# Moving the first bf16 piece of the table rows from the Vector engine to the Scalar engine's PSUM evacuation, with a retuned early share of the er spreading

A Trainium2 kernel in raw Bass, reviewed for correctness before it was run.

## The reference

~~~python
import numpy as np
import jax
import jax.numpy as jnp
def _softmax(x, axis=-1):
    return jax.nn.softmax(x, axis=axis)
def _gelu(x):
    return jax.nn.gelu(x, approximate=True)
def _silu(x):
    return jax.nn.silu(x)
def _sigmoid(x):
    return jax.nn.sigmoid(x)
def _layernorm(x, axis=-1, eps=1e-05):
    m = jnp.mean(x, axis=axis, keepdims=True)
    v = jnp.var(x, axis=axis, keepdims=True)
    return (x - m) / jnp.sqrt(v + eps)
def _scatter_add(tgt, idx, src, axis=0):
    return tgt.at[idx].add(src)
def _segment_sum(src, seg, n):
    return jax.ops.segment_sum(src, seg, n)
kernel_name = 'mk_gnn_resnorm_d2_gnn_r32_75f28a'
def setup_inputs(seed: int=0):
    np.random.seed(seed)
    _w = jnp.asarray
    def _rec_inputs():
        import jax
        import jax.numpy as jnp
        _gk = jax.random.key(seed)
        x = -0.0003713 + 1 * jax.random.normal(jax.random.fold_in(_gk, 1), (3125, 128), jnp.float32)
        src = jax.random.randint(jax.random.fold_in(_gk, 2), (100000,), 0, 3125, jnp.int32)
        dst = jax.random.randint(jax.random.fold_in(_gk, 3), (100000,), 0, 3125, jnp.int32)
        _o = jnp.argsort(dst, stable=True)
        src = src[_o]
        dst = dst[_o]
        edge_type_16 = jax.random.randint(jax.random.fold_in(_gk, 12), (100000,), 0, 16, jnp.int32)
        edge_weight = jax.random.uniform(jax.random.fold_in(_gk, 13), (100000,), jnp.float32, 0.0, 0.999998)
        return (x, src, dst, edge_type_16, edge_weight)
    x, src, dst, edge_type_16, edge_weight = _rec_inputs()
    def _L0_gnn_setup():
        import jax, jax.numpy as jnp
        import numpy as np
        LN_EPS = 1e-05
        N_NODES = 3125
        N_EDGES = 50000
        IN_FEATS = 128
        OUT_FEATS = 128
        key = jax.random.key(seed)
        k1, k2, k3, k4, k5 = jax.random.split(key, 5)
        feature = jax.random.normal(k1, (N_NODES, IN_FEATS), dtype=jnp.float32)
        src = jax.random.randint(k2, (N_EDGES,), 0, N_NODES, dtype=jnp.int32)
        dst = jax.random.randint(k3, (N_EDGES,), 0, N_NODES, dtype=jnp.int32)
        W = jax.random.normal(k4, (OUT_FEATS, IN_FEATS), dtype=jnp.float32) * (1.0 / np.sqrt(IN_FEATS))
        b = jax.random.normal(k5, (OUT_FEATS,), dtype=jnp.float32) * 0.01
        gamma = jnp.ones((IN_FEATS,), dtype=jnp.float32)
        beta = jnp.zeros((IN_FEATS,), dtype=jnp.float32)
        return {'feature': feature, 'src': src, 'dst': dst, 'W': W, 'b': b, 'gamma': gamma, 'beta': beta}
    _L0_gnn_all = _L0_gnn_setup()
    _L0_gnn_in = {k: v for k, v in _L0_gnn_all.items() if k in ('W', 'b', 'gamma', 'beta')}
    del _L0_gnn_all
    def _L1_gnn_setup():
        import jax, jax.numpy as jnp
        import numpy as np
        N, E, D, R, H, L = (30000, 15000, 128, 16, 4, 3)
        DH = D // H
        key = jax.random.key(seed)
        ks = jax.random.split(key, 16)
        s = 1.0 / np.sqrt(D)
        return {'feat': jax.random.normal(ks[0], (N, D), jnp.float32), 'src': jax.random.randint(ks[1], (E,), 0, N, jnp.int32), 'dst': jax.random.randint(ks[2], (E,), 0, N, jnp.int32), 'etype': jax.random.randint(ks[3], (E,), 0, R, jnp.int32), 'temporal_weight': jax.random.uniform(ks[4], (E,), jnp.float32), 'W_rel': jax.random.normal(ks[5], (L, R, D, D), jnp.float32) * s, 'b_rel': jnp.zeros((L, D), jnp.float32), 'W_loop': jax.random.normal(ks[6], (L, D, D), jnp.float32) * s, 'W_gat': jax.random.normal(ks[7], (L, D, D), jnp.float32) * s, 'attn_l': jax.random.normal(ks[8], (L, H, DH), jnp.float32) * s, 'attn_r': jax.random.normal(ks[9], (L, H, DH), jnp.float32) * s, 'b_gat': jnp.zeros((L, D), jnp.float32), 'W_fuse': jax.random.normal(ks[10], (2 * D, D), jnp.float32) * (1.0 / np.sqrt(2 * D)), 'b_fuse': jnp.zeros((D,), jnp.float32), 'W_gate': jax.random.normal(ks[11], (D + 1, D), jnp.float32) * s, 'b_gate': jnp.zeros((D,), jnp.float32)}
    _L1_gnn_all = _L1_gnn_setup()
    _L1_gnn_in = {k: v for k, v in _L1_gnn_all.items() if k in ('W_rel', 'b_rel', 'W_loop', 'W_gat', 'attn_l', 'attn_r', 'b_gat', 'W_fuse', 'b_fuse', 'W_gate', 'b_gate')}
    del _L1_gnn_all
    return {'x': x, 'src': src, 'dst': dst, 'edge_type_16': edge_type_16, 'edge_weight': edge_weight, 'L0_gnn_W': _L0_gnn_in['W'], 'L0_gnn_b': _L0_gnn_in['b'], 'L0_gnn_gamma': _L0_gnn_in['gamma'], 'L0_gnn_beta': _L0_gnn_in['beta'], 'L1_gnn_W_rel': _L1_gnn_in['W_rel'], 'L1_gnn_b_rel': _L1_gnn_in['b_rel'], 'L1_gnn_W_loop': _L1_gnn_in['W_loop'], 'L1_gnn_W_gat': _L1_gnn_in['W_gat'], 'L1_gnn_attn_l': _L1_gnn_in['attn_l'], 'L1_gnn_attn_r': _L1_gnn_in['attn_r'], 'L1_gnn_b_gat': _L1_gnn_in['b_gat'], 'L1_gnn_W_fuse': _L1_gnn_in['W_fuse'], 'L1_gnn_b_fuse': _L1_gnn_in['b_fuse'], 'L1_gnn_W_gate': _L1_gnn_in['W_gate'], 'L1_gnn_b_gate': _L1_gnn_in['b_gate']}
def reference(x, src, dst, edge_type_16, edge_weight, L0_gnn_W, L0_gnn_b, L0_gnn_gamma, L0_gnn_beta, L1_gnn_W_rel, L1_gnn_b_rel, L1_gnn_W_loop, L1_gnn_W_gat, L1_gnn_attn_l, L1_gnn_attn_r, L1_gnn_b_gat, L1_gnn_W_fuse, L1_gnn_b_fuse, L1_gnn_W_gate, L1_gnn_b_gate):
    import jax
    import jax.numpy as jnp
    def _L0_gnn_ref(feature, src, dst, W, b, gamma, beta):
        import jax, jax.numpy as jnp
        import numpy as np
        LN_EPS = 1e-05
        N_NODES = 3125
        N_EDGES = 50000
        IN_FEATS = 128
        OUT_FEATS = 128
        n_nodes = feature.shape[0]
        h = jax.ops.segment_sum(feature[src], dst, num_segments=n_nodes)
        mu = jnp.mean(h, axis=-1, keepdims=True)
        var = jnp.var(h, axis=-1, keepdims=True)
        h = (h - mu) * jax.lax.rsqrt(var + LN_EPS) * gamma + beta
        return h @ W.T + b
    def _L1_gnn_ref(feat, src, dst, etype, temporal_weight, W_rel, b_rel, W_loop, W_gat, attn_l, attn_r, b_gat, W_fuse, b_fuse, W_gate, b_gate):
        import jax, jax.numpy as jnp
        import numpy as np
        N, E, D, R, H, L = (30000, 15000, 128, 16, 4, 3)
        DH = D // H
        n = feat.shape[0]
        h = feat
        tw_mean = jnp.mean(temporal_weight)
        for l in range(L):
            ht = jnp.einsum('nd,rdo->nro', h, W_rel[l])
            msg = ht[src, etype]
            h_rel = jax.ops.segment_sum(msg, dst, num_segments=n)
            h_rel = h_rel + h @ W_loop[l] + b_rel[l]
            z = (h @ W_gat[l]).reshape(n, H, DH)
            el = jnp.sum(z * attn_l[l], axis=-1)
            er = jnp.sum(z * attn_r[l], axis=-1)
            e = jax.nn.leaky_relu(el[src] + er[dst], 0.2)
            m = jax.ops.segment_max(e, dst, num_segments=n)
            ex = jnp.exp(e - m[dst])
            denom = jax.ops.segment_sum(ex, dst, num_segments=n)
            alpha = ex / denom[dst]
            h_gat = jax.ops.segment_sum(alpha[:, :, None] * z[src], dst, num_segments=n)
            h_gat = h_gat.reshape(n, D) + b_gat[l]
            hc = jnp.concatenate([h_rel, h_gat], axis=1) @ W_fuse + b_fuse
            if l == 0:
                avg = jnp.full((n, 1), tw_mean, dtype=hc.dtype)
                gate = jax.nn.sigmoid(jnp.concatenate([hc, avg], axis=1) @ W_gate + b_gate)
                hc = hc * gate
            h = jax.nn.relu(hc)
        return h
    x = _layernorm(x + _L0_gnn_ref(x, src, dst, L0_gnn_W, L0_gnn_b, L0_gnn_gamma, L0_gnn_beta), axis=-1)
    x = _layernorm(x + _L1_gnn_ref(x, src, dst, edge_type_16, edge_weight, L1_gnn_W_rel, L1_gnn_b_rel, L1_gnn_W_loop, L1_gnn_W_gat, L1_gnn_attn_l, L1_gnn_attn_r, L1_gnn_b_gat, L1_gnn_W_fuse, L1_gnn_b_fuse, L1_gnn_W_gate, L1_gnn_b_gate), axis=-1)
    return x
_drawn_inputs = setup_inputs
def setup_inputs(seed=0):
    import zlib
    import numpy as np
    out = dict(_drawn_inputs(seed))
    spreads = {'L0_gnn_gamma': (1.0, 0.2),
     'L0_gnn_beta': (0.0, 0.1),
     'L1_gnn_b_rel': (0.0, 0.302),
     'L1_gnn_b_gat': (0.0, 0.295),
     'L1_gnn_b_fuse': (0.0, 0.1),
     'L1_gnn_b_gate': (0.0, 0.399)}
    factors = {'edge_weight': 8.0, 'L0_gnn_b': 3.423, 'L1_gnn_attn_r': 3.077}
    for name, (base, spread) in spreads.items():
        noise = np.random.default_rng([zlib.crc32(name.encode()), seed]).standard_normal(out[name].shape)
        drawn = base * np.exp(spread * noise) if base else spread * noise
        out[name] = jnp.asarray(drawn.astype(out[name].dtype))
    for name, factor in factors.items():
        out[name] = (out[name] * factor).astype(out[name].dtype)
    return out
~~~

## The kernel before

This version passed the check below.

Parts that the change does not touch are left out, as marked.

~~~python
import numpy as np
import concourse.bass as bass
from concourse import mybir
from contextlib import ExitStack
F32 = mybir.dt.float32
I32 = mybir.dt.int32
BF16 = mybir.dt.bfloat16
F16 = mybir.dt.float16
ALU = mybir.AluOpType
ACT = mybir.ActivationFunctionType
AX = mybir.AxisListType.X
D = 128
N = 3125
E = 100000
R = 16
H = 4
DH = D // H
L = 3
P = 125
TILES = E // P
KT = 4
PASSES = TILES // KT
NP = 5
TS = NP * KT
RING = (0, 1, 2, 0, 1)
SUPERS = PASSES // NP
W = 20
RC = R * W
HC = H * W
CH = 500
CHUNKS = -(-N // CH)
NPAD = CHUNKS * CH
CT = CH // P
CH2 = CT * D
PARTS = 3
SPLIT = D + H
ROW = SPLIT + PARTS * D // 2
SLOTS = TS // CT
LOOPED = (CHUNKS - 1) // 2 * 2
ER_EARLY = 3
LOOPED_ROWS = SLOTS // 2 * 2
SR = 100
SC = E // SR
SK = SC // P
HK = SK // 2
NR = -(-N // W)
FAR = 1.0e30
NONE = -1.0e28
WIDE = 60.0
WEIGHT_LOADS = 13 + 2 * L
EMPTY = 1.0e-37
OUT_PARTS = ((0, 8), (8, 16), (16, N // P))
EPS = 1e-5
SLOPE = 0.2
def spread(ap, dim, n):
    ap = ap.unsqueeze(dim)
    shape = list(ap.shape)
    shape[dim] = n
    return ap.broadcast_to(shape)
def chunks(engine, looped):
    with engine.Fori(0, looped // 2) as two:
        for b in range(2):
            yield engine.snap(two * 2 + b), CT, b
    for c in range(looped, CHUNKS):
        yield c, min(CT, N // P - c * CT), c % 2
def build(nc, x, src, dst, etype, eweight, w0, b0, gamma, beta, wrel, brel, wloop, wgat,
          attnl, attnr, bgat, wfuse, bfuse, wgate, bgate, out, tables, x1_dram, most_dram):
    ctx = ExitStack()
    with ctx:
        def sb(name, shape, dt=F32):
            return ctx.enter_context(nc.sbuf_tensor(name, shape, dt))
        def psum(name, shape):
            return ctx.enter_context(nc.psum_tensor(name, shape, F32))
        def sem(name):
            return ctx.enter_context(nc.semaphore(name))
        ident = sb("ident", [128, 128])
        ones = sb("ones", [128, 128])
        mean_w = sb("mean_w", [128, 128])
        iota = sb("iota", [128, 160])
        pidx_i = sb("pidx_i", [128, 1], I32)
        pidx = sb("pidx", [128, 1])
        eps = sb("eps", [128, 1])
        wrel_sb = sb("wrel_sb", [128, R, D])
        wloop_sb = sb("wloop_sb", [128, L, D])
        wgat_sb = sb("wgat_sb", [128, L, D])
        wfuse_sb = sb("wfuse_sb", [128, 2, D])
        wgate_sb = sb("wgate_sb", [128, D])
        w0t = sb("w0t", [128, D])
        cols = sb("cols", [128, 8 + 2 * L])
        GAMMA, BETA, BFUSE, BGATE, WTW, GB, TW = range(7)
        BREL, BGAT = 8, 8 + L
        centre = sb("centre", [128, 2, D])
        row_w = sb("row_w", [128, SPLIT])
        wl = sb("wl", [128, L, H])
        wr = sb("wr", [128, L, H])
        wr_b = sb("wr_b", [128, H, P])
        dst_t = sb("dst_t", [P, TILES])
        ety_t = sb("ety_t", [P, TILES])
        src_t = sb("src_t", [P, TILES + TS], I32)
        gmin0 = sb("gmin0", [P, PASSES])
        gbase = sb("gbase", [P, PASSES])
        base_i = sb("base_i", [P, SUPERS, 8], I32)
        rounds_f = sb("rounds_f", [P, 2])
        rounds_i = sb("rounds_i", [P, 1], I32)
        er_b = sb("er_b", [128, H, NPAD])
        acc = sb("acc", [128, 3, NPAD])
        h_t = sb("h_t", [128, NPAD])
        el_all = sb("el_all", [P, CHUNKS * CT, H])
        gmx = sb("gmx", [P, H])
        idx = sb("idx", [P, 2, TS], I32)
        rows = sb("rows", [P, TS, ROW])
        var = sb("var", [P, 3, CHUNKS * CT])
        rows_b = rows[:, :, :].bitcast(BF16)
        rel = sb("rel", [P, 3, KT, RC], BF16)
        wts = sb("wts", [P, 3, KT, HC])
        agg_flat = sb("agg_flat", [128, 5 * CH])
        agg = agg_flat[:, 0:NP * (RC + HC)].rearrange("p (a c) -> p a c", a=NP)
        part = sb("part", [128, 3, NP * W])
        ld = sb("ld", [P, TILES])
        iota16 = sb("iota16", [P, RC], F16)
        far = sb("far", [P, TS, W])
        relkey = sb("relkey", [P, TILES])
        att = sb("att", [P, 2, KT, H, W])
        raw, score = att[:, 0, :, :, :], att[:, 1, :, :, :]
        raw_f = raw.rearrange("p t h w -> p t (h w)")
        rest = att[:, :, :, :, :].rearrange("p a t h w -> p (a t h w)")[:, 0:CT * D].rearrange("p (k d) -> p k d", d=D)
        att_flat = att[:, :, :, :, :].rearrange("p a t h w -> p (a t h w)")
        gspan, base_f = att_flat[:, 0:PASSES], att_flat[:, PASSES:2 * PASSES]
        score_f = score.rearrange("p t h w -> p t (h w)")
        mwin = sb("mwin", [P, 2, H, W])
        small = sb("small", [128, 160])
        mwin_f = mwin[:, :, :, :].rearrange("p a h w -> p a (h w)")
        el_wide = small[:, 110:111].bitcast(I32)
        head_of, win_of = small[0:HC, 40:40 + H], small[0:HC, 50:50 + W]
        most_col, most_rhs = small[0:HC, 100:101], small[0:HC, 75:75 + W]
        most_el = acc[0:H, 0, :]
        iota_i = agg_flat[:, 0:RC].bitcast(I32)
        stage = [agg_flat[:, i * CH:(i + 1) * CH] for i in range(5)]
        staged = [sb("staged", [128, CH]), stage[0]]
        er_flat = er_b[:, :, :].rearrange("p a b -> p (a b)")
        tiled = lambda i: er_flat[0:P, i * CHUNKS * CH2:(i + 1) * CHUNKS * CH2]
        x_rows = er_flat[0:P, 0:N // P * D].rearrange("p (k d) -> p k d", d=D)
        normed, squares = tiled(1), tiled(2)
        normed_rows = normed[:, 0:N // P * D].rearrange("p (k d) -> p k d", d=D)
        squares_rows = squares[:, 0:N // P * D].rearrange("p (k d) -> p k d", d=D)
        seq_i = [er_flat[0:SR, NPAD + i * SC:NPAD + (i + 1) * SC].bitcast(I32) for i in range(3)]
        seq_f = [er_flat[0:SR, NPAD + (3 + i) * SC:NPAD + (4 + i) * SC] for i in range(3)]
        attn_b = [er_flat[:, NPAD + i * 3 * D:NPAD + (i + 1) * 3 * D] for i in range(2)]
        banks = psum("banks", [128, 8, 512])
        bank = [banks[:, i, :] for i in range(8)]
        pair = [banks[0:P, k:k + 2, :].rearrange("p b (t c) -> p (b t) c", c=512 // 2) for k in (4, 6)]
        s = {}
        def S(name):
# ... lines 154 to 159 left out
        WRITES = (-(-CHUNKS // 2), CHUNKS // 2)
# ... lines 161 to 167 left out
        def _(sp):
# ... lines 169 to 194 left out
            for l in range(L):
# ... lines 196 to 201 left out
                for c in range(CHUNKS):
                    sp.wait_ge(S("table_rows"), l * CHUNKS + c + 1)
                    if c >= 2:
                        sp.wait_ge(table_written[c % 2], 16 * (l * WRITES[c % 2] + c // 2))
                    tiles, slot = min(CT, N // P - c * CT), c % SLOTS * CT
                    sp.dma_start(tables[l][c * CH:c * CH + tiles * P, :].rearrange("(k p) f -> p k f", p=P),
                                 rows[:, slot:slot + tiles, :]).then_inc(table_written[c % 2], 16)
                sp.wait_ge(S("el_wide_set"), l + 1)
                sp.nop(nofuse=True)
# ... lines 211 to 237 left out
        def _(pool):
# ... lines 239 to 257 left out
            for stage_no in range(L + 1):
# ... lines 259 to 307 left out
                def stage_features(c, tiles, b, n, source, ready, count):
# ... lines 309 to 311 left out
                    nc.gpsimd.tensor_copy(staged[b][:, 0:tiles * P], source[:, bass.ds(c * CH, tiles * P)]
                                          ).then_inc(S("staged"), 1)
                k0 = (stage_no + 1) * CHUNKS
                if stage_no == 0:
                    for c, tiles, b in chunks(pool, LOOPED):
                        stage_features(c, tiles, b, c, acc[:, 0, :], "sums_ready", 1)
                for c, tiles, b in chunks(pool, LOOPED):
                    if stage_no == 1 or stage_no == L:
                        stage_features(c, tiles, b, c + k0, h_t[:, :], "h_changed", c + (CHUNKS * (stage_no == L) + 1))
                    else:
                        stage_features(c, tiles, b, c + k0, h_t[:, :], "h_set", c + (stage_no * CHUNKS + 1))
                if stage_no < L:
                    nc.gpsimd.memset(acc[:, 0:2, :], 0.0)
                    nc.gpsimd.memset(acc[:, 2, :], EMPTY).then_inc(S("sums_cleared"), 1)
                    pool.wait_ge(S("rows_major"), k0 + CHUNKS + 2)
                    nc.gpsimd.memset(agg_flat[:, :], 0.0).then_inc(S("zeros_set"), 1)
        @block.tensor
        def _(pe):
# ... lines 330 to 367 left out
            def rows_product(n, tiles, b, width, w):
                pe.wait_ge(S("staged"), n + 1)
                pe.wait_ge(S("pair_kept"), n + 1)
                for k in range(tiles):
                    t = mm(pair[b][:, k, 0:width], staged[b][:, k * P:(k + 1) * P], w)
                t.then_inc(S("rows_major"), 1)
            def spread_er(c, tiles, l):
# ... lines 375 to 390 left out
            for stage_no in range(L + 1):
                if stage_no:
# ... lines 393 to 395 left out
                    pe.nop(nofuse=True)
                    with pe.Fori(0, ER_EARLY) as c:
                        spread_er(c, CT, l)
                    pe.wait_ge(S("el_max"), stage_no)
# ... lines 400 to 404 left out
                    l = stage_no - 1
                    with pe.Fori(ER_EARLY, CHUNKS - 1) as c:
                        spread_er(c, CT, l)
                    spread_er(CHUNKS - 1, N // P - (CHUNKS - 1) * CT, l)
# ... lines 409 to 427 left out
                with pe.Fori(0, rounds) as j:
                    pe.wait_ge(S("restarted"), j + (1 if stage_no == 0 else rounds * stage_no + 1))
                    pe.nop(nofuse=True)
                    with pe.Fori(0, SUPERS) as sp_no:
# ... lines 432 to 441 left out
                        else:
                            qa = pe.snap((rounds * (stage_no - 1) + j) * SUPERS + sp_no)
                            for i in range(NP):
# ... lines 445 to 447 left out
                                for t in range(KT):
                                    for k in range(PARTS):
                                        c0 = 2 * SPLIT + k * D
                                        mm(bank[RING[i]][:, 0:RC], rows_b[:, i * KT + t, c0:c0 + D],
                                           rel[:, RING[i], t, :], t == 0 and k == 0, t == KT - 1 and k == PARTS - 1)
                                pe.wait_ge(S("weights_set"), qa * NP + (i + 2))
# ... lines 454 to 498 left out
                for c, tiles, b in chunks(pe, LOOPED):
                    n = c + (stage_no + 1) * CHUNKS
                    if stage_no < L:
                        rows_product(n, tiles, b, SPLIT, row_w[:, :])
                    else:
                        rows_product(n, tiles, b, D, centre[:, 0, :])
        @block.vector
        def _(dve):
            v = nc.vector
            def linker(name, base=0):
                n = [0]
                def link(ins):
# ... lines 511 to 513 left out
                return link
            link = linker("dve_prologue")
            dve.wait_ge(S("iotas"), 2)
            v.tensor_copy(iota[:, :], iota_i[:, 0:160])
# ... lines 518 to 530 left out
            link(v.tensor_reduce(small[0:SR, 2:4], two, AX, ALU.max))
            link(v.tensor_tensor(small[0:SR, 4:6], small[0:SR, 2:4], small[0:SR, 0:2], ALU.subtract))
            scale = [1.0, float(W), 1.0]
            dsts = [dst_t, ety_t, src_t]
# ... lines 535 to 561 left out
            v.tensor_scalar(stage[3][:, D:D + P], mean_w[:, 0:P], float(D), cols[:, BETA:BETA + 1], ALU.mult, ALU.mult)
            v.tensor_tensor(centre[:, 0, :], ident[:, :], mean_w[:, :], ALU.subtract)
            v.tensor_copy(row_w[:, 0:D], ident[:, :]).then_inc(S("w0_scaled"), 1)
            dve.wait_ge(S("loops_transposed"), 1)
# ... lines 566 to 593 left out
            def add_part(n3, addr, name, base, done):
                lk = linker(name, base)
                for i in range(NP):
                    a = acc[:, 0:n3, bass.ds(addr[i], W)]
# ... lines 598 to 605 left out
            def start_round(name, j, keyed):
                nk = 7 if keyed else 3
                lk = linker(name, j * (nk + 1))
                if keyed:
                    dve.wait_ge(S("weights_set"), j * PASSES + 1)
                lk(v.tensor_scalar(base_f, gbase[:, :], float(N), None, ALU.min))
                lk(v.tensor_copy(base_i[:, :, 0:NP], base_f.rearrange("p (s a) -> p s a", a=NP)))
                lk(v.tensor_tensor(ld[:, :].rearrange("p (a b) -> p a b", b=KT),
                                   dst_t[:, :].rearrange("p (a b) -> p a b", b=KT),
                                   spread(gbase[:, :], 2, KT), ALU.subtract))
                if keyed:
                    lk(v.tensor_scalar(relkey[:, :], ld[:, :], -(W - 1) / 2.0, None, ALU.add))
# ... lines 618 to 627 left out
            def find_most(l):
                lk = linker(f"most_start{l}")
                lk(v.tensor_reduce(head_of, ident[0:HC, 0:HC].rearrange("p (h w) -> p h w", w=W), AX, ALU.add))
                lk(v.tensor_reduce(win_of, ident[0:HC, 0:HC].rearrange("p (h w) -> p w h", w=W), AX, ALU.add))
# ... lines 632 to 634 left out
                with dve.Fori(0, rounds) as j:
                    start_round(f"most_round{l}", j, False)
                    with dve.Fori(0, SUPERS) as sp_no:
# ... lines 638 to 641 left out
                        bases = values(cur)
                        lk = linker(f"most_steps{l}", ql * (2 + 2 * NP))
                        lk(v.tensor_tensor(far[:, :, :], spread(iota[0:P, 0:W], 1, TS),
                                           spread(ld[:, bass.ds(sp_no * TS, TS)], 2, W), ALU.not_equal))
# ... lines 646 to 666 left out
                v.memset(small[0:1, 131:132], 0.0).then_inc(S(f"window_used{l}"), 1)
                lk = linker(f"most_end{l}")
                lk(v.memset(most_el, 0.0))
            def sweep(stage_no, exact):
                l = stage_no - 1
                lk = linker("sweep_start", stage_no)
                lk(v.tensor_copy(gbase[:, :], gmin0[:, :]))
                with dve.Fori(0, rounds) as j:
# ... lines 675 to 682 left out
                    with dve.Fori(0, SUPERS) as sp_no:
# ... lines 684 to 695 left out
                        else:
                            qa = dve.snap((rounds * l + j) * SUPERS + sp_no)
                            lk = linker("far_steps", qa * 2)
                            lk(v.tensor_tensor(far[:, :, :], cols_w, ld_s, ALU.not_equal))
                            lk(v.tensor_scalar(far[:, :, :], far[:, :, :], -FAR, None, ALU.mult))
                            for i in range(NP):
                                g0 = i * KT
                                lk = linker("score_steps", (qa * NP + i) * 3)
                                er_w = er_b[0:P, :, bass.ds(bases[i], W)]
                                dve.wait_ge(gathered[i], (sp_no + 1) * (16 * KT))
# ... lines 706 to 719 left out
                                v.tensor_tensor(score_f, score_f,
                                                spread(mwin[:, 1, :, :].rearrange("p h w -> p (h w)"), 1, KT),
                                                ALU.subtract).then_inc(S("scores_set"), 1)
                                dve.wait_ge(S("passes_done"), q * NP + (4, 5, 5, 6, 7)[i])
                                for t in range(KT):
                                    ins = v.tensor_scalar(rel[:, RING[i], t, :], iota16[:, :],
                                                          relkey[:, bass.ds(sp_no * TS + (g0 + t), 1)], None,
                                                          ALU.is_equal)
                                ins.then_inc(S("onehots"), 1)
                                if i == 2:
                                    addr = values(prev)
                                    dve.wait_ge(S("part_ready"), qa + (stage_no + 1))
                                    add_part(3, addr, "added", qa * (NP - 1), "part_kept")
                            for a, b in zip(prev, bases):
                                dve.reg_mov(a, b)
                    end_round("rounds_layer" if stage_no else "rounds_first", jl, stage_no > 0)
            for stage_no in range(L + 1):
                l = stage_no - 1
                if stage_no:
                    lk = linker("largest_el", (stage_no - 1) * 5)
                    dve.wait_ge(S("el_kept"), CHUNKS * stage_no)
                    els = el_all[:, 0:N // P, :].rearrange("p n h -> p h n")
                    v.tensor_reduce(small[0:P, 0:H], els, AX, ALU.max)
                    lk(v.tensor_reduce(small[0:P, 8:8 + H], els, AX, ALU.min))
                    v.tensor_scalar(small[0:P, H:2 * H], small[0:P, 8:8 + H], -1.0, None, ALU.mult
                                    ).then_inc(S("el_max"), 1)
                    dve.wait_ge(S("el_max_t"), stage_no)
                    lk(v.tensor_reduce(small[0:2 * H, 16:17], bank[5][0:2 * H, 0:P], AX, ALU.max))
                    v.tensor_scalar(small[0:2 * H, 20:20 + 2 * H], ident[0:2 * H, 0:2 * H], small[0:2 * H, 16:17],
                                    None, ALU.mult).then_inc(S("el_diag"), 1)
                    dve.wait_ge(S("el_max_b"), stage_no)
                    lk(v.tensor_copy(gmx[:, :], bank[2][0:P, 0:H]))
                    lk(v.tensor_tensor(small[0:P, 30:30 + H], gmx[:, :], bank[2][0:P, H:2 * H], ALU.add))
                    lk(v.tensor_reduce(small[0:P, 35:36], small[0:P, 30:30 + H], AX, ALU.max))
                    v.tensor_scalar(el_wide[0:P, :], small[0:P, 35:36], WIDE, None, ALU.is_gt
                                    ).then_inc(S("el_wide_set"), 1)
                    dve.wait_ge(S("sums_cleared"), stage_no)
                    dve.wait_ge(S("el_wide_set"), stage_no)
                    dve.nop(nofuse=True)
                    for r_ in prev:
                        dve.reg_mov(r_, 0)
                    dve.load(wide, el_wide[0:1, :])
                    with dve.If_eq(wide, 1):
                        find_most(l)
                if stage_no:
                    with dve.If_eq(wide, 1):
                        sweep(stage_no, True)
                    with dve.Else():
                        sweep(stage_no, False)
                else:
                    sweep(0, False)
                if stage_no:
                    qe = dve.snap(rounds * (SUPERS * stage_no))
                    addr = values(prev)
                    dve.wait_ge(S("part_ready"), qe + (stage_no + 1))
                    add_part(3, addr, "added_last", l * (NP - 1), "part_kept")
                lr = min(stage_no, L - 1)
                v.tensor_copy(row_w[:, D:SPLIT], wl[:, lr, :])
                v.tensor_copy(wr_b[:, :, :], spread(wr[:, lr, :], 2, P)).then_inc(S("sums_ready"), 1)
                def squares_sum(c, tiles, n):
                    dve.wait_ge(S("squared"), n + 1)
                    v.tensor_reduce(var[:, 0, bass.ds(c * CT, tiles)],
                                    squares[:, bass.ds(c * CH2, tiles * D)].rearrange("p (k d) -> p k d", d=D),
                                    AX, ALU.add).then_inc(S("var_set"), 1)
                def deviation(n):
                    v.tensor_scalar(var[:, 1, 0:N // P], var[:, 0, 0:N // P], 1.0 / D, None, ALU.mult).then_inc(S("var_mean"), 1)
                    dve.wait_ge(S("deviation"), n + 1)
                    v.reciprocal(var[:, 2, 0:N // P], var[:, 2, 0:N // P]).then_inc(S("var_inverse"), 1)
                    dve.wait_ge(S("var_inverse"), n + 1)
                per_node = lambda k, a=0, b=N // P: spread(var[:, k, a:b], 2, D)
                if stage_no == 0:
                    for c, tiles, b in chunks(dve, LOOPED):
                        squares_sum(c, tiles, c)
                    dve.wait_ge(S("var_set"), CHUNKS)
                    deviation(0)
                    dve.wait_ge(S("pair_kept"), CHUNKS + 2)
                    lk = linker("residual_steps")
                    lk(v.tensor_tensor(normed_rows, normed_rows, per_node(2), ALU.mult))
                    lk(v.tensor_tensor(normed_rows, normed_rows, x_rows, ALU.add))
                    lk(v.tensor_reduce(var[:, 0, 0:N // P], normed_rows, AX, ALU.add))
                    lk(v.tensor_scalar(var[:, 1, 0:N // P], var[:, 0, 0:N // P], 1.0 / D, None, ALU.mult))
                    v.tensor_tensor(normed_rows, normed_rows, per_node(1), ALU.subtract).then_inc(S("x1_centred"), 1)
                    dve.wait_ge(S("x1_squared"), 1)
                    lk(v.tensor_reduce(var[:, 0, 0:N // P], squares_rows, AX, ALU.add))
                    deviation(1)
                    for a, b in OUT_PARTS:
                        v.tensor_tensor(normed_rows[:, a:b, :], normed_rows[:, a:b, :], per_node(2, a, b), ALU.mult
                                        ).then_inc(S("x1_rows"), 1)
                else:
                    fb = l * CHUNKS
                    for c, tiles, b in chunks(dve, LOOPED):
                        cc = bass.ds(c * CH, tiles * P)
                        v.reciprocal(acc[:, 2, cc], acc[:, 2, cc]).then_inc(S("den_inverse"), 1)
                        dve.wait_ge(S("den_inverse"), c + (fb + 1))
                        v.tensor_tensor(acc[:, 1, cc], acc[:, 1, cc], acc[:, 2, cc], ALU.mult
                                        ).then_inc(S("branches"), 1)
                    if stage_no in (1, L):
                        if stage_no == L:
                            dve.wait_ge(S("x1_back"), 16)
                        for c, tiles, b in chunks(dve, LOOPED):
                            cc = bass.ds(c * CH, tiles * P)
                            dve.wait_ge(S("h_set"), c + (stage_no * CHUNKS + 1))
                            if stage_no == 1:
                                dve.wait_ge(S("gate_set"), c + 2)
                            if stage_no == 1:
                                ins = v.tensor_tensor(h_t[:, cc], h_t[:, cc], acc[:, 2, cc], ALU.mult)
                            else:
                                ins = v.tensor_tensor(h_t[:, cc], h_t[:, cc], er_b[:, 0, cc], ALU.add)
                            ins.then_inc(S("h_changed"), 1)
                if stage_no < L:
                    k0 = stage_no * CHUNKS
                    for c, tiles, b in chunks(dve, LOOPED_ROWS):
                        slot = bass.ds((c % SLOTS if isinstance(c, int) else c) * CT, tiles)
                        full = rows[:, slot, 0:D]
                        piece = [rows_b[:, slot, 2 * SPLIT + k * D:2 * SPLIT + (k + 1) * D] for k in range(PARTS)]
                        left = rest[:, 0:tiles, :]
                        lk = linker("piece_steps", (c + k0) * 3)
                        dve.wait_ge(S("pair_kept"), c + (k0 + CHUNKS + 3))
                        lk(v.tensor_copy(piece[0], full))
                        v.tensor_copy(el_all[:, bass.ds(c * CT, tiles), :], rows[:, slot, D:SPLIT]
                                      ).then_inc(S("el_kept"), 1)
                        lk(v.tensor_tensor(left, full, piece[0], ALU.subtract))
                        lk(v.tensor_copy(piece[1], left))
                        v.tensor_tensor(piece[2], left, piece[1], ALU.subtract).then_inc(S("table_rows"), 1)
                else:
                    for c, tiles, b in chunks(dve, LOOPED):
                        squares_sum(c, tiles, c + CHUNKS)
                    dve.wait_ge(S("var_set"), 2 * CHUNKS)
                    deviation(2)
                    for a, b in OUT_PARTS:
                        v.tensor_tensor(normed_rows[:, a:b, :], normed_rows[:, a:b, :], per_node(2, a, b), ALU.mult
                                        ).then_inc(S("out_rows"), 1)
        @block.scalar
        def _(act):
            a_ = nc.scalar
            act.wait_ge(S("rounds_set"), 1)
            rounds = act.value_load(rounds_i[0:1, 0:1], min_val=1, max_val=NR)
            act.wait_ge(S("passes_done"), NP)
            act.wait_ge(S("folded"), 1)
            def centred_kept(c, tiles, b, part_no):
                a_.activation(squares[:, bass.ds(c * CH2, tiles * D)].rearrange("p (k d) -> p k d", d=D),
                              pair[b][:, 0:tiles, 0:D], ACT.Square).then_inc(S("squared"), 1)
                a_.activation(normed[:, bass.ds(c * CH2, tiles * D)].rearrange("p (k d) -> p k d", d=D),
                              pair[b][:, 0:tiles, part_no * D:(part_no + 1) * D], ACT.Copy).then_inc(S("pair_kept"), 1)
            def deviation(n):
                act.wait_ge(S("var_mean"), n + 1)
                a_.activation(var[:, 2, 0:N // P], var[:, 1, 0:N // P], ACT.Sqrt, bias=eps[0:P, 0:1]).then_inc(S("deviation"), 1)
            def keep_agg(i, q):
                act.wait_ge(S("passes_done"), q * NP + (i + (NP + 1)))
                a_.activation(agg[:, i, :], bank[RING[i]][:, 0:RC + HC], ACT.Copy).then_inc(S("agg_kept"), 1)
            def keep_den(qa, stage_no):
                act.wait_ge(S("part_kept"), qa + stage_no)
                for h in range(H):
                    den = bank[3][h * DH:(h + 1) * DH, 0:NP * HC].rearrange("p (i g w) -> p i g w", g=H, w=W)
                    ins = a_.activation(part[h * DH:(h + 1) * DH, 2, :].rearrange("p (i w) -> p i w", w=W),
                                        den[:, :, h, :], ACT.Copy)
                ins.then_inc(S("den_kept"), 1)
            def keep_part(qa, stage_no):
                act.wait_ge(S("projected"), qa + stage_no)
                a_.activation(part[:, 0, :], bank[4][:, 0:NP * W], ACT.Copy)
                a_.activation(part[:, 1, :], bank[5][:, 0:NP * W], ACT.Copy).then_inc(S("part_ready"), 1)
            for stage_no in range(L + 1):
                if stage_no:
                    a_.activation(small[:, 150:151], eps[:, 0:1], ACT.Exp)
                    for c, tiles, b in chunks(act, LOOPED):
                        width = tiles * P + (W if tiles < CT else 0)
                        for h in range(H):
                            act.wait_ge(S("er_major"), (c + (stage_no - 1) * CHUNKS) * H + (h + 1))
                            a_.activation(er_b[0:P, h, bass.ds(c * CH, width)], bank[6 + h % 2][0:P, 0:width], ACT.Copy
                                          ).then_inc(S("er_kept"), 1)
                    act.wait_ge(S("banks_zeroed"), stage_no)
                with act.Fori(0, rounds) as j:
                    with act.Fori(0, SUPERS) as sp_no:
                        q = act.snap((rounds * stage_no + j) * SUPERS + sp_no)
                        if stage_no == 0:
                            act.wait_ge(S("passes_done"), (q + 2) * NP)
                            a_.activation(part[:, 0, :], bank[0][:, 0:NP * W], ACT.Copy).then_inc(S("sum_ready"), 1)
                        else:
                            qa = act.snap((rounds * (stage_no - 1) + j) * SUPERS + sp_no)
                            def exponent(i):
                                act.wait_ge(S("scores_set"), qa * NP + (i + 1))
                                a_.activation(wts[:, RING[i], :, :], score_f, ACT.Exp
                                              ).then_inc(S("weights_set"), 1)
                            keep_agg(3, q - 1)
                            exponent(0)
                            keep_agg(4, q - 1)
                            keep_den(qa, stage_no)
                            exponent(1)
                            keep_part(qa, stage_no)
                            keep_agg(0, q)
                            exponent(2)
                            keep_agg(1, q)
                            exponent(3)
                            keep_agg(2, q)
                            exponent(4)
                if stage_no:
                    qe = act.snap(rounds * (SUPERS * stage_no))
                    q = act.snap(rounds * (SUPERS * (stage_no + 1)))
                    keep_agg(3, q - 1)
                    keep_agg(4, q - 1)
                    keep_den(qe, stage_no)
                    keep_part(qe, stage_no)
                if stage_no == 0:
                    for c, tiles, b in chunks(act, LOOPED):
                        act.wait_ge(S("rows_major"), c + 3)
                        centred_kept(c, tiles, b, 1)
                    deviation(0)
                    act.wait_ge(S("x1_centred"), 1)
                    a_.activation(squares_rows, normed_rows, ACT.Square).then_inc(S("x1_squared"), 1)
                    deviation(1)
                    for c in range(CHUNKS):
                        act.wait_ge(S("x1_turned"), c + 1)
                        n = min(CH, N - c * CH)
                        a_.activation(h_t[:, c * CH:c * CH + n], bank[c % 2][:, 0:n], ACT.Copy
                                      ).then_inc(S("h_set"), 1)
                else:
                    l = stage_no - 1
                    if l == 0:
                        act.wait_ge(S("x1_saved"), 16)
                    for c, tiles, b in chunks(act, LOOPED):
                        width = tiles * P
                        cc = bass.ds(c * CH, width)
                        act.wait_ge(S("fused"), c + (l * CHUNKS + 1))
                        if l == 0:
                            a_.activation(acc[:, 0, cc], bank[1][:, 0:width], ACT.Identity,
                                          bias=cols[:, BREL + l:BREL + l + 1]).then_inc(S("gate_in"), 1)
                        a_.activation(h_t[:, cc], bank[1][:, 0:width], ACT.Relu,
                                      bias=cols[:, BREL + l:BREL + l + 1]).then_inc(S("h_set"), 1)
                    if l == 0:
                        for c, tiles, b in chunks(act, LOOPED):
                            width = tiles * P
                            act.wait_ge(S("gated"), c + 1)
                            a_.activation(acc[:, 2, bass.ds(c * CH, width)], bank[2][:, 0:width], ACT.Sigmoid,
                                          bias=cols[:, GB:GB + 1]).then_inc(S("gate_set"), 1)
                k0 = (stage_no + 1) * CHUNKS
                for c, tiles, b in chunks(act, LOOPED_ROWS):
                    if stage_no < L and isinstance(c, int) and c >= SLOTS:
                        act.wait_ge(table_written[(c - SLOTS) % 2], 16 * (stage_no * WRITES[(c - SLOTS) % 2] + 1))
                    act.wait_ge(S("rows_major"), c + (k0 + 3))
                    if stage_no < L:
                        slot = bass.ds((c % SLOTS if isinstance(c, int) else c) * CT, tiles)
                        a_.activation(rows[:, slot, 0:SPLIT], pair[b][:, 0:tiles, 0:SPLIT], ACT.Copy
                                      ).then_inc(S("pair_kept"), 1)
                    else:
                        centred_kept(c, tiles, b, 0)
                if stage_no == L:
                    deviation(2)
NAMES = ["x", "src", "dst", "edge_type_16", "edge_weight", "L0_gnn_W", "L0_gnn_b", "L0_gnn_gamma", "L0_gnn_beta",
         "L1_gnn_W_rel", "L1_gnn_b_rel", "L1_gnn_W_loop", "L1_gnn_W_gat", "L1_gnn_attn_l", "L1_gnn_attn_r",
         "L1_gnn_b_gat", "L1_gnn_W_fuse", "L1_gnn_b_fuse", "L1_gnn_W_gate", "L1_gnn_b_gate"]
def kernel(**inputs):
    import concourse.bacc as bacc
    from concourse.bass_utils import run_bass_kernel_spmd
    nc = bacc.Bacc("TRN2", target_bir_lowering=False, num_devices=1)
    arrays, args = {}, []
    for name in NAMES:
        a = np.ascontiguousarray(inputs[name])
        arrays[f"in_{name}"] = a
        args.append(nc.dram_tensor(f"in_{name}", a.shape, mybir.dt.from_np(a.dtype), kind="ExternalInput").ap())
    out = nc.dram_tensor("out_x", (N, D), F32, kind="ExternalOutput").ap()
    tables = [nc.dram_tensor(f"table{l}", (N, ROW), F32, kind="Internal").ap() for l in range(L)]
    x1_dram = nc.dram_tensor("x1_t", (D, NPAD), F32, kind="Internal").ap()
    most_dram = nc.dram_tensor("most_el", (H, NPAD), F32, kind="Internal").ap()
    build(nc, *args, out, tables, x1_dram, most_dram)
    return run_bass_kernel_spmd(nc, [arrays], core_ids=[0]).results[0]["out_x"]
~~~

## The change

Each fp32 feature row is stored in the layer table with three bf16 pieces whose sum reproduces it. The first piece is now produced by the Scalar engine straight from the PSUM pair, next to its existing fp32 copy, so the Vector engine runs one operation and one self-wait fewer per chunk. The step count of the `piece_steps` semaphore is lowered to match. `ER_EARLY` drops from 3 to 2, because the Vector engine reaches `el_max` sooner and the Tensor engine needs less filler work before it.

~~~diff
--- before.py
+++ after.py
@@ -36,9 +36,9 @@
 SPLIT = D + H
 ROW = SPLIT + PARTS * D // 2
 SLOTS = TS // CT
 LOOPED = (CHUNKS - 1) // 2 * 2
-ER_EARLY = 3
+ER_EARLY = 2
 LOOPED_ROWS = SLOTS // 2 * 2
 SR = 100
 SC = E // SR
 SK = SC // P
@@ -832,14 +832,13 @@
                         slot = bass.ds((c % SLOTS if isinstance(c, int) else c) * CT, tiles)
                         full = rows[:, slot, 0:D]
                         piece = [rows_b[:, slot, 2 * SPLIT + k * D:2 * SPLIT + (k + 1) * D] for k in range(PARTS)]
                         left = rest[:, 0:tiles, :]
-                        lk = linker("piece_steps", (c + k0) * 3)
+                        lk = linker("piece_steps", (c + k0) * 2)
                         dve.wait_ge(S("pair_kept"), c + (k0 + CHUNKS + 3))
-                        lk(v.tensor_copy(piece[0], full))
+                        lk(v.tensor_tensor(left, full, piece[0], ALU.subtract))
                         v.tensor_copy(el_all[:, bass.ds(c * CT, tiles), :], rows[:, slot, D:SPLIT]
                                       ).then_inc(S("el_kept"), 1)
-                        lk(v.tensor_tensor(left, full, piece[0], ALU.subtract))
                         lk(v.tensor_copy(piece[1], left))
                         v.tensor_tensor(piece[2], left, piece[1], ALU.subtract).then_inc(S("table_rows"), 1)
                 else:
                     for c, tiles, b in chunks(dve, LOOPED):
@@ -957,8 +956,9 @@
                         act.wait_ge(table_written[(c - SLOTS) % 2], 16 * (stage_no * WRITES[(c - SLOTS) % 2] + 1))
                     act.wait_ge(S("rows_major"), c + (k0 + 3))
                     if stage_no < L:
                         slot = bass.ds((c % SLOTS if isinstance(c, int) else c) * CT, tiles)
+                        a_.activation(rows_b[:, slot, 2 * SPLIT:2 * SPLIT + D], pair[b][:, 0:tiles, 0:D], ACT.Copy)
                         a_.activation(rows[:, slot, 0:SPLIT], pair[b][:, 0:tiles, 0:SPLIT], ACT.Copy
                                       ).then_inc(S("pair_kept"), 1)
                     else:
                         centred_kept(c, tiles, b, 0)
~~~

## The check

The check is the build for the chip, then a run in the instruction-level simulator with its race detector on. The run must end, and the outputs must be finite and agree with the reference within bounds. The ways it can end:

A. it passes
B. a data race: two accesses to the same memory (SBUF, PSUM or DRAM) that nothing orders, a PSUM bank conflict among them
C. a semaphore race: a wait that different increments can meet, or an increment or clear that is not ordered with a wait and can change what the wait sees
D. deadlock or hang: instructions wait on each other for ever, whether the build finds the cycle, the simulator stops, or the run times out
E. NaN or inf turns up in an output or on the way
F. wrong values: finite, but they differ from the reference by more than the check allows
G. a read of memory that was never written or still holds another tile's data, or an access out of bounds
H. the build refuses the kernel: no space, an operand or instruction that the hardware rules do not allow, or a check of the builder such as low-precision accumulation
I. the chip stops the program with an error

## The review, before the run

**New ACT write, ACT to DVE.** The write to `rows_b[:, slot, 2 * SPLIT:2 * SPLIT + D]` carries no increment. The next ACT instruction increments `pair_kept`, and DVE waits `c + (k0 + CHUNKS + 3)` before `left = full - piece[0]`. The unchanged kernel already relies on this pattern. `keep_part` writes `part[:, 0, :]` without an increment, then `part[:, 1, :]` with `part_ready`, and DVE reads both. Safe.

**ACT to the table DMA.** SP waits on `table_rows`, which DVE raises after waiting on `pair_kept`. This chain already covered `rows[:, slot, 0:SPLIT]`, which ACT also wrote. Safe.

**Slot reuse.** `SLOTS` is 5 and `CHUNKS` is 7, so c=5 and c=6 reuse slots 0 and 1. The `table_written` wait comes before both activations, so the DMA's read and DVE's earlier read of `piece[0]` are finished. Safe.

**After the sweep.** PE reads the pieces as matmul operands during the sweep. ACT writes only after `rows_major >= c + (k0 + 3)`, which PE raises after those matmuls in its program order. Full-row table gathers also cover `0:SPLIT`, which ACT already overwrote at this point. The piece therefore meets no new gather hazard. Safe.

**PSUM pair.** Both ACT reads of `pair[b]` precede the `pair_kept` increment, and `rows_product` waits on it before refilling. The second read still falls inside the guarded interval, so PE cannot share the banks with it.

**Overlap in `rows`.** The fp32 part is 132 columns, bytes 0 to 528. The bf16 piece starts at element 264, byte 528. The two ACT writes are disjoint and aligned. DVE used the same dynamic slice of `rows_b` before. The c=6 tail has one tile, and both sides slice it with `tiles`.

**`piece_steps` count.** The old loop had three `lk` calls (copy, subtract, copy) with base `* 3`. The new one has two (subtract, copy) with base `* 2`. The index `c + k0` runs over 0..20 for stages 0 to 2 without gaps, so the bases are continuous and no wait is unreachable or met early. `el_kept` and `table_rows` still rise once per chunk.

**Read-after-write on DVE.** `left` is linked before `piece[1]` reads it, and `piece[1]` is linked before `piece[2]` reads it.

**`left` across trips.** This place deserves the least trust. `rest` is a single buffer. Before, the linked copy of `piece[0]` stood between chunk c's last read of `left` and chunk c+1's write. Now only `wait_ge(S("pair_kept"))` stands there, and it does not prove that chunk c's `piece[2]` is complete.

What remains is a write after a read on one in-order engine. The Trainium skill's "VectorE: DVE Perf Modes" says the next op does not start until the pipe empties. Its measured same-engine failure is read-after-write, where written data is not yet visible. An older instruction's reads should not be overtaken, so this should be legal. A detector demanding a semaphore for every same-engine pair would object, and no visible unlinked pair of this kind closes the question completely.

**First use of `rest` per stage.** It aliases `raw`, `score`, `gspan` and `base_f`. ACT's last score read precedes its `pair_kept` increment. DVE's own uses precede the linked `added_last` or residual steps. Safe.

**`ER_EARLY`.** PE runs chunks 0–1, the `el_max` block, chunks 2–5, then chunk 6. Each chunk occurs once and in ascending order, so ACT's `er_major` waits are unchanged. DVE reaches `el_max` from `el_kept` without needing er chunks, so no cycle forms. The maximum uses banks 5 and 2, while er uses 6 and 7. Bank 5's last ACT reader precedes `pair_kept`, which DVE awaited before `el_kept` and hence before `el_max`. Safe.

**Numerics.** `piece[0]` is the bf16 rounding of the same PSUM value as `full`. Any rounding difference moves into `left`, so the three-piece sum still represents the row. `Copy` into bf16 SBUF is an ordinary cast and accumulates nothing.

Chances: A 77%, B 14%, C 1%, D 2%, E 1%, F 2%, G 1%, H 2%, I 0%.

Forecast: A

## The result

The version failed with a data race.

~~~text
RaceCondition: Single-core race (core 0)
WRITE(att) without proper synchronization with prior op READ(att) which is DVE instruction #328, but this WRITE is only synchronized with DVE instructions through #327.
Prior Instruction I-3717 : DVE TensorTensor out=[dt.bfloat16@rows_set:R[DVE_tmp_3722][[12960, 125], [648, 4], [1, 128]]] in=[dt.float32@att_set:[[640, 125], [1, 512]], dt.bfloat16@rows_set:R[DVE_tmp_3712][[12960, 125], [648, 4], [1, 128]]] op=AluOpType.subtract  update:S[table_rows]++1
Current Instruction I-3727 : DVE TensorTensor out=[dt.float32@att_set:[[640, 125], [1, 512]]] in=[dt.float32@rows_set:R[DVE_tmp_3736][[6480, 125], [324, 4], [1, 128]], dt.bfloat16@rows_set:R[DVE_tmp_3744][[12960, 125], [648, 4], [1, 128]]] op=AluOpType.subtract  update:S[piece_steps]++1
~~~

## The repair

A later version passed the same check. Against the failing version:

~~~diff
--- before.py
+++ after.py
@@ -834,18 +834,19 @@
                         piece = [rows_b[:, slot, 2 * SPLIT + k * D:2 * SPLIT + (k + 1) * D] for k in range(PARTS)]
                         left = rest[:, 0:tiles, :]
                         lk = linker("piece_steps", (c + k0) * 2)
                         dve.wait_ge(S("pair_kept"), c + (k0 + CHUNKS + 3))
                         lk(v.tensor_tensor(left, full, piece[0], ALU.subtract))
                         v.tensor_copy(el_all[:, bass.ds(c * CT, tiles), :], rows[:, slot, D:SPLIT]
                                       ).then_inc(S("el_kept"), 1)
                         lk(v.tensor_copy(piece[1], left))
                         v.tensor_tensor(piece[2], left, piece[1], ALU.subtract).then_inc(S("table_rows"), 1)
+                        dve.wait_ge(S("table_rows"), c + (k0 + 1))
                 else:
                     for c, tiles, b in chunks(dve, LOOPED):
                         squares_sum(c, tiles, c + CHUNKS)
                     dve.wait_ge(S("var_set"), 2 * CHUNKS)
                     deviation(2)
                     for a, b in OUT_PARTS:
                         v.tensor_tensor(normed_rows[:, a:b, :], normed_rows[:, a:b, :], per_node(2, a, b), ALU.mult
                                         ).then_inc(S("out_rows"), 1)
         @block.scalar
~~~

## Why

**The fault.** `rest` is one buffer inside `att`, and every chunk's `left` starts at the same place in it (chunk 6 takes one tile, the others four). The last operation of a chunk, `v.tensor_tensor(piece[2], left, piece[1], ALU.subtract).then_inc(S("table_rows"), 1)`, reads `left`. In the failing version, the next chunk's first Vector operation, `lk(v.tensor_tensor(left, full, piece[0], ALU.subtract))`, writes it. No wait between them depends on that read having finished.

The waits on this path, in order, are these.

1. `lk(v.tensor_copy(piece[1], left))` raises `piece_steps` and is waited for. The Vector engine is now synchronized with itself up to that copy.
2. The `piece[2]` subtract raises only `table_rows`. In the code shown, only the SP engine waits on that semaphore.
3. The next chunk waits on `pair_kept`, which ACT raises. For chunks 0 to 4, ACT's own wait there is on `rows_major`. For c=5 it also waits on `table_written`, which covers chunk 0, and for c=6 it covers chunk 1. Neither reaches the preceding chunk's `piece[2]`.
4. The write to `left` is then issued. Its own `lk` waits only after it, which is too late.

The tool's message matches. The prior instruction is the bfloat16 subtract that updates `table_rows`. The current one is the float32 subtract into `att` that updates `piece_steps`. The prior read is DVE instruction #328 and the write is synchronized "through #327". By code order, #327 is the linked copy into `piece[1]`.

Both instructions address `rows` through registers, so both lie in the looped chunks. The growing instruction numbers suggest the two copies of the loop body, b = 0 then b = 1. By the code's count of Vector instructions, #328 is the `piece[2]` subtract of chunk 0 in stage 0. By the code, the same gap stands at all six boundaries between the seven chunks, in each of three stages.

**Why the earlier version passed.** There, `lk(v.tensor_copy(piece[0], full))` stood first in each chunk. It does not touch `left`, but it comes after the previous `piece[2]` on the same engine, and the kernel waited for it before writing `left`. That wait also covered the older read. Moving the copy to ACT removed the wait with it.

**The repair.** The added line `dve.wait_ge(S("table_rows"), c + (k0 + 1))` makes the Vector engine wait for its own `piece[2]` before the next trip. On this engine `k0` is `stage_no * CHUNKS`, and `table_rows` rises once per chunk. The target runs from 1 at the first chunk to 14 + 6 + 1 = 21 at the last, and each is reached exactly when that chunk's `piece[2]` completes. The increment comes from an earlier instruction of the same engine, so the wait cannot deadlock.

This is a real ordering of the two accesses, not a silenced check. It puts one self-wait per chunk back, so only the copy itself stays off the Vector engine. Its cost in time is not shown.

**Unrelated lines.** `ER_EARLY = 2`, ACT's bf16 write and the base `(c + k0) * 2` all remain in the version that passed.

## On a chip

Nothing shown measures a write after a read between two Vector instructions. The Trainium skill's "VectorE: DVE Perf Modes" measures stale data for a read after a write without a semaphore, and says both that the next op waits for the pipe to empty and that an op which is not held starts earlier. Harm to this pair seems unlikely, because the older op streams its reads ahead of the newer op's writes, but that is an inference, and the evidence settles only that the checker objects.

## The review in hindsight

The review found the cause and chose another letter. It named `left` as the place that deserves the least trust, said that the linked copy of `piece[0]` used to stand between the read and the write, and said that `pair_kept` "does not prove that chunk c's `piece[2]` is complete".

The wrong step followed: "An older instruction's reads should not be overtaken, so this should be legal." That judged the pair by what an in-order engine probably does. The check runs a race detector, and its letter B covers two accesses that nothing orders, with no exception for one engine. The statement cited from the skill page was also only half of what it says, since the same section adds that an op which is not held starts earlier.

The review noted that no visible unlinked pair gave a precedent, then left B at 14%. The visible code gave no precedent for leaving such a pair unordered. In `residual_steps`, the reduce that reads `normed_rows` is linked, and so is the step after it, before the subtract overwrites `normed_rows`, though those links are also needed for the reads of `var` and so do not settle the question. With an unordered pair in hand and no line that closed it, the forecast should have been B.

## What to carry to other kernels

When an instruction with a linked wait is moved to another engine, list everything that wait ordered, not only the data the instruction produced. A wait on a later operation can be all that protects an older read of a scratch buffer reused every trip. For a single-buffered scratch, find the wait that covers the last reader of one trip before the first writer of the next, on the same engine too. Here the race detector reported a write after a read between two Vector instructions, where no semaphore wait covered the read.
